# Expert feed-forward stage regrouped from two 512-row units to four 256-row units per chunk, with buffers, counts and host steps resized to match

A Trainium2 kernel in raw Bass, reviewed for correctness before it was run.

## The reference

~~~python
import numpy as np
import jax
import jax.numpy as jnp
def _softmax(x, axis=-1):
    return jax.nn.softmax(x, axis=axis)
def _gelu(x):
    return jax.nn.gelu(x, approximate=True)
def _silu(x):
    return jax.nn.silu(x)
def _sigmoid(x):
    return jax.nn.sigmoid(x)
def _layernorm(x, axis=-1, eps=1e-05):
    m = jnp.mean(x, axis=axis, keepdims=True)
    v = jnp.var(x, axis=axis, keepdims=True)
    return (x - m) / jnp.sqrt(v + eps)
def _scatter_add(tgt, idx, src, axis=0):
    return tgt.at[idx].add(src)
def _segment_sum(src, seg, n):
    return jax.ops.segment_sum(src, seg, n)
kernel_name = 'mk_vit_tower_postln_d1_tok_img256_r4_6442ec'
def setup_inputs(seed: int=0):
    np.random.seed(seed)
    _w = jnp.asarray
    def _rec_inputs():
        import jax
        import jax.numpy as jnp
        _rk = jax.random.key(seed)
        x = -0.000395706 + 0.999959 * jax.random.normal(jax.random.fold_in(_rk, 1), (32, 1, 224, 224), jnp.float32)
        return x
    x = _rec_inputs()
    def _L0_tok_setup():
        import jax, jax.numpy as jnp
        import numpy as np
        IMAGE_SIZE = 224
        PATCH_SIZE = 7
        EMBED_DIM = 64
        NUM_PATCHES = (IMAGE_SIZE // PATCH_SIZE) ** 2
        PATCH_DIM = PATCH_SIZE ** 2
        key = jax.random.key(seed)
        kx, kw, kb, kp = jax.random.split(key, 4)
        x = jax.random.normal(kx, (64, 1, IMAGE_SIZE, IMAGE_SIZE), dtype=jnp.float32)
        bound = 1.0 / np.sqrt(PATCH_DIM)
        W = jax.random.uniform(kw, (EMBED_DIM, PATCH_DIM), minval=-bound, maxval=bound, dtype=jnp.float32)
        b = jax.random.uniform(kb, (EMBED_DIM,), minval=-bound, maxval=bound, dtype=jnp.float32)
        pos = jax.random.uniform(kp, (1, NUM_PATCHES, EMBED_DIM), dtype=jnp.float32)
        return {'x': x, 'W': W, 'b': b, 'pos': pos}
    _L0_tok_all = _L0_tok_setup()
    _L0_tok_in = {k: v for k, v in _L0_tok_all.items() if k in ('W', 'b', 'pos')}
    del _L0_tok_all
    def _L0_attn_setup():
        import jax, jax.numpy as jnp
        import numpy as np
        import math
        B, S, D = (4, 1024, 64)
        key = jax.random.key(seed)
        ks = jax.random.split(key, 9)
        s = 1.0 / math.sqrt(D)
        return {'src': jax.random.normal(ks[0], (B, S, D), dtype=jnp.float32), 'Wq': jax.random.normal(ks[1], (D, D), dtype=jnp.float32) * s, 'bq': jax.random.normal(ks[2], (D,), dtype=jnp.float32) * s, 'Wk': jax.random.normal(ks[3], (D, D), dtype=jnp.float32) * s, 'bk': jax.random.normal(ks[4], (D,), dtype=jnp.float32) * s, 'Wv': jax.random.normal(ks[5], (D, D), dtype=jnp.float32) * s, 'bv': jax.random.normal(ks[6], (D,), dtype=jnp.float32) * s, 'Wo': jax.random.normal(ks[7], (D, D), dtype=jnp.float32) * s, 'bo': jax.random.normal(ks[8], (D,), dtype=jnp.float32) * s}
    _L0_attn_all = _L0_attn_setup()
    _L0_attn_in = {k: v for k, v in _L0_attn_all.items() if k in ('Wq', 'bq', 'Wk', 'bk', 'Wv', 'bv', 'Wo', 'bo')}
    del _L0_attn_all
    def _L0_ffn_setup():
        import math
        import jax, jax.numpy as jnp
        import numpy as np
        CAPACITY_FACTOR = 1.25
        key = jax.random.key(seed)
        ks = jax.random.split(key, 5)
        B, L, D, F, E = (8, 2048, 64, 256, 8)
        h = jax.random.normal(ks[0], (B, L, D), dtype=jnp.float32)
        gate_w = jax.random.normal(ks[1], (D, E), dtype=jnp.float32) * 0.02
        gate_b = jnp.zeros((E,), dtype=jnp.float32)
        w1 = jax.random.normal(ks[2], (E, D, F), dtype=jnp.float32) * (1.0 / math.sqrt(D))
        b1 = jnp.zeros((E, F), dtype=jnp.float32)
        w2 = jax.random.normal(ks[3], (E, F, D), dtype=jnp.float32) * (1.0 / math.sqrt(F))
        b2 = jnp.zeros((E, D), dtype=jnp.float32)
        return {'h': h, 'gate_w': gate_w, 'gate_b': gate_b, 'w1': w1, 'b1': b1, 'w2': w2, 'b2': b2}
    _L0_ffn_all = _L0_ffn_setup()
    _L0_ffn_in = {k: v for k, v in _L0_ffn_all.items() if k in ('gate_w', 'gate_b', 'w1', 'b1', 'w2', 'b2')}
    del _L0_ffn_all
    return {'x': x, 'L0_tok_W': _L0_tok_in['W'], 'L0_tok_b': _L0_tok_in['b'], 'L0_tok_pos': _L0_tok_in['pos'], 'L0_attn_Wq': _L0_attn_in['Wq'], 'L0_attn_bq': _L0_attn_in['bq'], 'L0_attn_Wk': _L0_attn_in['Wk'], 'L0_attn_bk': _L0_attn_in['bk'], 'L0_attn_Wv': _L0_attn_in['Wv'], 'L0_attn_bv': _L0_attn_in['bv'], 'L0_attn_Wo': _L0_attn_in['Wo'], 'L0_attn_bo': _L0_attn_in['bo'], 'L0_ffn_gate_w': _L0_ffn_in['gate_w'], 'L0_ffn_gate_b': _L0_ffn_in['gate_b'], 'L0_ffn_w1': _L0_ffn_in['w1'], 'L0_ffn_b1': _L0_ffn_in['b1'], 'L0_ffn_w2': _L0_ffn_in['w2'], 'L0_ffn_b2': _L0_ffn_in['b2']}
def reference(x, L0_tok_W, L0_tok_b, L0_tok_pos, L0_attn_Wq, L0_attn_bq, L0_attn_Wk, L0_attn_bk, L0_attn_Wv, L0_attn_bv, L0_attn_Wo, L0_attn_bo, L0_ffn_gate_w, L0_ffn_gate_b, L0_ffn_w1, L0_ffn_b1, L0_ffn_w2, L0_ffn_b2):
    import jax
    import jax.numpy as jnp
    def _L0_tok_ref(x, W, b, pos):
        import jax, jax.numpy as jnp
        import numpy as np
        IMAGE_SIZE = 224
        PATCH_SIZE = 7
        EMBED_DIM = 64
        NUM_PATCHES = (IMAGE_SIZE // PATCH_SIZE) ** 2
        PATCH_DIM = PATCH_SIZE ** 2
        B = x.shape[0]
        p = PATCH_SIZE
        n = IMAGE_SIZE // p
        patches = x.reshape(B, n, p, n, p).transpose(0, 1, 3, 2, 4).reshape(B, n * n, p * p)
        out = jnp.einsum('bnd,ed->bne', patches, W) + b + pos
        return out
    def _L0_attn_ref(src, Wq, bq, Wk, bk, Wv, bv, Wo, bo):
        import jax, jax.numpy as jnp
        import numpy as np
        import math
        B, S, D = (4, 1024, 64)
        q = src @ Wq.T + bq
        k = src @ Wk.T + bk
        v = src @ Wv.T + bv
        row_mask = (q[:, :, 0] != 0) & (k[:, :, 0] != 0)
        mask = row_mask[:, :, None]
        scale = 1.0 / math.sqrt(D)
        scores = jnp.einsum('bid,bjd->bij', q, k) * scale
        scores = jnp.where(mask, scores, jnp.float32(-1000000000.0))
        prob = jax.nn.softmax(scores, axis=-1)
        prob = jnp.where(mask, prob, 0.0)
        out = jnp.einsum('bij,bjd->bid', prob, v)
        return out @ Wo.T + bo
    def _L0_ffn_ref(h, gate_w, gate_b, w1, b1, w2, b2):
        import math
        import jax, jax.numpy as jnp
        import numpy as np
        CAPACITY_FACTOR = 1.25
        B, L, D = h.shape
        E = gate_w.shape[1]
        T = B * L
        C = max(1, math.ceil(CAPACITY_FACTOR * T / E))
        x = h.reshape(T, D)
        logits = x @ gate_w + gate_b
        probs = jax.nn.softmax(logits, axis=-1)
        idx = jnp.argmax(probs, axis=-1)
        prb = jnp.take_along_axis(probs, idx[:, None], axis=1)[:, 0]
        one_hot = jax.nn.one_hot(idx, E, dtype=jnp.float32)
        pos = (jnp.cumsum(one_hot, axis=0) * one_hot).sum(-1).astype(jnp.int32) - 1
        kept = pos < C
        pos_safe = jnp.where(kept, pos, C)
        buf = jnp.zeros((E, C, D), dtype=h.dtype).at[idx, pos_safe].set(x, mode='drop')
        hmid = jax.nn.relu(jnp.einsum('ecd,edf->ecf', buf, w1) + b1[:, None, :])
        ybuf = jnp.einsum('ecf,efd->ecd', hmid, w2) + b2[:, None, :]
        pos_g = jnp.minimum(pos, C - 1)
        y_tok = ybuf[idx, pos_g] * (prb * kept)[:, None]
        y = y_tok.reshape(B, L, D)
        y = jnp.nan_to_num(y, nan=0.0, posinf=10000.0, neginf=-10000.0)
        return y
    h = _L0_tok_ref(x, L0_tok_W, L0_tok_b, L0_tok_pos)
    h = _layernorm(h + _L0_attn_ref(h, L0_attn_Wq, L0_attn_bq, L0_attn_Wk, L0_attn_bk, L0_attn_Wv, L0_attn_bv, L0_attn_Wo, L0_attn_bo), axis=-1)
    h = _layernorm(h + _L0_ffn_ref(h, L0_ffn_gate_w, L0_ffn_gate_b, L0_ffn_w1, L0_ffn_b1, L0_ffn_w2, L0_ffn_b2), axis=-1)
    return h
_drawn_inputs = setup_inputs
def setup_inputs(seed=0):
    import zlib
    import numpy as np
    out = dict(_drawn_inputs(seed))
    spreads = {'L0_ffn_gate_b': (0.0, 0.1), 'L0_ffn_b1': (0.0, 0.8), 'L0_ffn_b2': (0.0, 0.8)}
    factors = {'L0_attn_bq': 4.446, 'L0_attn_bk': 8.0}
    for name, (base, spread) in spreads.items():
        noise = np.random.default_rng([zlib.crc32(name.encode()), seed]).standard_normal(out[name].shape)
        drawn = base * np.exp(spread * noise) if base else spread * noise
        out[name] = jnp.asarray(drawn.astype(out[name].dtype))
    for name, factor in factors.items():
        out[name] = (out[name] * factor).astype(out[name].dtype)
    return out
~~~

## The kernel before

This version passed the check below.

Parts that the change does not touch are left out, as marked.

~~~python
from contextlib import ExitStack
import numpy as np
import concourse.bass as bass
from concourse import mybir
F32 = mybir.dt.float32
F32R = mybir.dt.float32r
BF16 = mybir.dt.bfloat16
U32 = mybir.dt.uint32
ALU = mybir.AluOpType
ACT = mybir.ActivationFunctionType
AX = mybir.AxisListType
NB = 32
S = 1024
D = 64
PATCH = 49
P = 128
NT = S // P
T = NB * S
E = 8
FF = 256
CAP = -(-5 * T // (4 * E))
EPS = 1e-5
FAR = float(1 << 20)
FMAX = 3.4028235e38
ROW = D + 2
KTOK = D + 1 + PATCH
KA = D + 1
CG = D + E
GH = CG + 2
GP = D - 1 + GH
GT = CG + 1
HALF = 512
HB = FF // P
W1C = FF + 1
W2C = HB * D + HB
UNIT = 512
UT = UNIT // P
CHR = 2 * UNIT
REGION = T + UNIT
DUMMY = E * REGION
SLOTS = DUMMY + UNIT
BIG = float(1 << 19)
PACK = 1 << 19
NC = (NB * S // UNIT + E) // 2
HOST = [*range(8, NB + 1)]
INSIDE = len(HOST)
def image_of(c):
    if c < INSIDE:
        return (HOST[c] - 3) // 2 * 2
    for n in (NB - 4, NB - 2):
        if c < n - 3:
            return n
    return NB - 1
IMAGE = [image_of(c) for c in range(NC)]
TABLES = sorted(set(IMAGE))
TAKEN = [2 * IMAGE.count(n) for n in TABLES]
STARTS = [sum(TAKEN[:i]) for i in range(len(TABLES))]
UNITS = sum(TAKEN)
LEFT = max(TAKEN)
LAST = IMAGE.index(NB - 1)
NBUF = 3
NOUT = 4
WIDE = (P, P, 1, E, E, NT, E, E * E, LEFT, E, E + 1)
DEEP = (KTOK, D, D, D, E, 1, KA)
def build(nc, x, posT, wqk, wide, deep, w1, w2, out):
    slots = nc.dram_tensor("slots", (SLOTS, ROW), F32, kind="Internal").ap()
    with ExitStack() as ctx:
        def sb(name, shape, dt=F32):
            return ctx.enter_context(nc.sbuf_tensor(name, shape, dt))
        def ps(name, shape):
            return ctx.enter_context(nc.psum_tensor(name, shape, F32))
        def sem(name):
            return ctx.enter_context(nc.semaphore(name))
        def views(tile, widths):
            at, parts = 0, []
            for w in widths:
                parts.append(tile[:, at:at + w])
                at += w
            return parts
        c_wide = sb("c_wide", [P, sum(WIDE)])
        c_deep = sb("c_deep", [D, sum(DEEP)])
        (c_id, c_strict, c_sum, c_desc, c_slot0, c_tok, c_gb, c_tri, c_unit, c_base,
         c_next) = views(c_wide, WIDE)
        w_t, c_centre, w_v, w_oT, w_g, w_bv, w_bl = views(c_deep, DEEP)
# ... lines 85 to 143 left out
        idx = sb("idx", [P, 2, NT], U32)
        rows = sb("rows", [P, 2, NT, ROW])
        t_cnt = sb("t_cnt", [P, E], U32)
        t_f = sb("t_f", [P, E], U32)
# ... lines 148 to 152 left out
        t_da = sb("t_da", [P, E])
        t_rd = sb("t_rd", [P, LEFT, E])
        t_r = sb("t_r", [P, LEFT])
        t_rb = sb("t_rb", [P, LEFT])
        t_m = sb("t_m", [P, E])
        t_l = sb("t_l", [P, E])
        t_x = sb("t_x", [P, E])
        t_up = sb("t_up", [P, E], U32)
        t_s = sb("t_s", [P, E + 1])
        t_ex = sb("t_ex", [P, LEFT])
        t_rc = sb("t_rc", [P, LEFT])
        tab = sb("tab", [P, UNITS], U32)
        b_w1 = sb("b_w1", [P, NBUF, W1C])
        b_w2 = sb("b_w2", [P, NBUF, 2, W2C])
        b_in = sb("b_in", [P, NBUF, 2, UT, ROW])
        b_x = sb("b_x", [P, NBUF, UT, 2 * D])
        b_xT = sb("b_xT", [P, UNIT])
        b_h = sb("b_h", [P, HB, 2, UNIT])
        b_yT = sb("b_yT", [P, UNIT])
        b_eps = sb("b_eps", [P, 1])
        b_p = sb("b_p", [P, NT, D])
        b_fin = sb("b_fin", [P, NT, D], mybir.dt.uint8)
        b_pos = sb("b_pos", [P, NT, D])
        b_neg = sb("b_neg", [P, NT, D])
        b_n = sb("b_n", [P, NT, D])
        b_u = sb("b_u", [P, NT, D])
        b_mu = sb("b_mu", [P, NT])
        b_mm = sb("b_mm", [P, NT])
        b_c = sb("b_c", [P, NT, D])
        b_sq = sb("b_sq", [P, NT, D])
        b_vs = sb("b_vs", [P, NT])
        b_sd = sb("b_sd", [P, NT])
        b_rs = sb("b_rs", [P, NT])
        b_o = sb("b_o", [P, NOUT, NT, D])
        b_ix = sb("b_ix", [P, NOUT, NT], U32)
        p_misc = ps("p_misc", [P, 2, HALF])
        p_sm = ps("p_sm", [P, 2, HALF])
        p_st = ps("p_st", [P, 2, HALF])
        p_u = ps("p_u", [P, 2, HALF])
        def flat(t):
            return t[:, :, :].rearrange("p a b -> p (a b)")
        def tiles(t, w):
            return t[:, :, 0:4 * w].rearrange("p a (t c) -> p a t c", c=w)
        def four(ap):
            return ap.rearrange("p (a t) c -> p a t c", a=2)
        def per_token(ap, n):
            return ap.unsqueeze(2).broadcast_to([P, NT, n])
        def per_column_e(ap, n):
            return ap.unsqueeze(1).broadcast_to([P, n, E])
        def per_column(ap, n):
            return ap.unsqueeze(1).broadcast_to([P, NT, n])
        def unit_rows(at):
            return slots[bass.ds(at, UNIT), :].rearrange("(p j) w -> p j w", j=UT)
        out_rows = out.rearrange("b s d -> (b s) d")
        turned = tiles(p_misc, GT)
        p_pos = p_sm[:, 1, 0:NT * E].rearrange("p (j e) -> p j e", e=E)
        p_cnt = p_sm[:, 1, NT * E:NT * E + E]
        def banks(c):
            if c < INSIDE:
                return p_misc[:, 0, :], (p_misc, p_misc), p_misc[:, 0, :]
            return p_st[:, 0, :], (p_misc, p_u), p_sm[:, 0, :]
        def back_place(c):
            return p_misc[:, 1, :] if c < INSIDE and HOST[c] < NB else p_st[:, 1, :]
        def turned_back(c):
            return back_place(c).rearrange("p (j u d) -> p u j d", j=UT, d=D)
        w_loaded = sem("w_loaded")
        x_loaded = [sem(f"x_loaded{i}") for i in range(2)]
        spread_qk = [sem(f"spread_qk{i}") for i in range(3)]
        spread_r = [sem(f"spread_r{i}") for i in range(2)]
        free_stored = sem("free_stored")
        table_step = sem("table_step")
        table_ready = sem("table_ready")
        scattered = [sem(f"scattered{i}") for i in range(2)]
        const_set = sem("const_set")
        pool_set = sem("pool_set")
        setup_v = sem("setup_v")
        setup_p = sem("setup_p")
# ... lines 230 to 283 left out
        POOL_SET = 2
        GS = 13
        NW = 5
        def of_parity(n, p, per):
            return (per // 2) * n + per - (per // 2) * p
        def run_windows(step, rounds):
# ... lines 290 to 292 left out
            rounds(zip(order[2:], order[1:], order))
        def chunk_of(b):
            return HOST.index(b) if b in HOST else None
        def max_place(n, j):
            return p_st if isinstance(n, int) and n == 0 and j % 2 else p_sm
        def after(eng, s, value):
            if not isinstance(value, int) or value > 0:
# ... lines 300 to 308 left out
        def _(sp):
            for dst, src in ((c_deep[:, :], deep), (w_qk[:, :], wqk), (c_wide[:, :], wide),
                             (xt[0:D, 0, :], posT), (xt[0:D, 1, :], posT)):
                sp.dma_start(dst, src).then_inc(w_loaded, 16)
            for p in range(2):
                sp.dma_start(xt[KA:KTOK, p, :], x[p, :, :]).then_inc(x_loaded[p], 16)
            sp.dma_start(xr[KA:KTOK, :], x[1, :, :]).then_inc(raw_loaded, 16)
            def store_free_rows():
                sp.wait_ge(pool_set, POOL_SET)
                for e in range(E + 1):
                    sp.dma_start(unit_rows(e * REGION), free[:, :, :]).then_inc(free_stored, 16)
            def load_patches(n, p):
                sp.wait_ge(v_done, 2 * n - 2)
                sp.wait_ge(w_loaded, 16 * NW)
                sp.dma_start(xt[KA:KTOK, p, :], x[n, :, :]).then_inc(x_loaded[p], 16)
            def load_chunk(c):
                r = c % NBUF
                sp.wait_ge(table_ready, TABLES.index(IMAGE[c]) + 1)
                at, e = [], []
                for u in range(2):
                    named = sp.value_load(tab[0:1, 2 * c + u:2 * c + u + 1], min_val=0,
                                          max_val=PACK * (E - 1) + DUMMY)
                    at.append((named & (PACK - 1)).with_bounds(min_val=0, max_val=DUMMY))
                    e.append((named >> 19).with_bounds(min_val=0, max_val=E - 1))
                if c == 0:
                    sp.wait_ge(free_stored, 16 * (E + 1))
                for p in range(2):
                    sp.wait_ge(scattered[p], 16 * NT * ((IMAGE[c] + 2 - p) // 2))
                if c >= NBUF:
                    sp.wait_ge(b_u_ready, c - NBUF + 1)
                    sp.wait_ge(b_yT_ready, c - NBUF + 1)
                for u in range(2):
                    sp.dma_start(b_x[:, r, :, u * D:(u + 1) * D], unit_rows(at[u])[:, :, 0:D])\
                        .then_inc(c_loaded[r], 16)
                    sp.dma_start(b_in[:, r, u, :, :], unit_rows(at[u])).then_inc(c_loaded[r], 16)
                    sp.dma_start(b_w1[u * D:(u + 1) * D, r, :], w1[bass.ds(e[u], 1), :, :].rearrange("a k f -> (a k) f"))\
                        .then_inc(c_loaded[r], 16)
                    sp.dma_start(b_w2[:, r, u, :], w2[bass.ds(e[u], 1), :, :].rearrange("a k f -> (a k) f"))\
                        .then_inc(c_loaded[r], 16)
            def step(b, c, third, has):
                par, tri = c % 2, (c + 2) % 3
                if b == 2:
                    store_free_rows()
                if has(2):
                    made, used = sp.lower_val(b + 3), sp.lower_val(NT * b)
                    sp.wait_ge(hi_ready, made)
                    sp.wait_ge(lo_ready, made)
                    if has(-1):
                        sp.wait_ge(st_done, used)
                    for dst, src in ((mQ[tri][0:D, :], hi[par][0:D, :]), (mQ[tri][D:P, :], hi[par][0:D, :]),
                                     (sK[tri][0:D, :], hi[par][D:P, :]), (sK[tri][D:P, :], lo[par][D:P, :])):
                        sp.dma_start(dst.bitcast(F32), src.bitcast(F32)).then_inc(spread_qk[tri], 16)
                if has(4):
                    sp.wait_ge(xl_ready, b + 4)
                    sp.wait_ge(w_loaded, 16 * NW)
                    sp.dma_start(xr[KA:KTOK, :], x[b + 4, :, :]).then_inc(raw_loaded, 16)
                if chunk_of(b + 1) is not None:
                    load_chunk(chunk_of(b + 1))
                if has(3) and has(0):
                    load_patches(b + 3, 1 - par)
                if has(2):
                    if has(0):
                        sp.wait_ge(st_done, NT * b + NT)
                    for dst, src in ((mR[par][0:D, :], lo[par][0:D, :]), (sR[par][0:D, :], hi[par][D:P, :])):
                        sp.dma_start(dst.bitcast(F32), src.bitcast(F32)).then_inc(spread_r[par], 16)
                if has(3) and has(1) and not has(0):
                    load_patches(b + 3, 1 - par)
            def rounds(alone):
                for c in range(INSIDE, NC):
                    load_chunk(c)
            run_windows(step, rounds)
            for r in range(NOUT):
                sp.wait_ge(b_scattered[r], 16 * NT * NC // NOUT)
        @block.tensor
        def _(pe):
            pe.wait_ge(w_loaded, 16 * NW)
            pe.wait_ge(setup_v, 1)
            pe.matmul(p_misc[0:D, 0, 0:D], w_v[:, :], w_oTp[:, :], start=True, stop=True)
            pe.matmul(p_misc[0:D, 1, 0:E], c_centre[:, :], w_g[:, :], start=True, stop=True)
            pe.matmul(p_sm[0:D, 0, 0:1], w_oTp[:, :], w_bv[:, :], start=True, stop=True)\
                .then_inc(setup_p, 1)
            pe.wait_ge(setup_v, 2)
            pe.matmul(p_st[0:KA, 0, 0:CG], w_bl[:, :], w_cg[:, :], start=True, stop=True)
            pe.matmul(p_st[:, 1, 0:CG], w_lj[:, :], w_cg[:, :], start=True, stop=True)\
                .then_inc(setup_p, 1)
            pe.matmul(p_u[0:KTOK, 0, 0:2 * D], w_e[:, :], w_qk[:, :], start=True, stop=True)
            pe.wait_ge(setup_v, 3)
            pe.matmul(p_u[0:KTOK, 1, 0:GP], w_e[:, :], w_all[:, :], start=True, stop=True)\
                .then_inc(setup_p, 1)
            pe.wait_ge(setup_v, 4)
            def qk_product(n, p):
# ... lines 400 to 402 left out
                after(pe, v_ready, 2 * n - 2)
                if chunk_of(n - 3) is not None:
                    pe.wait_ge(b_yT_ready, chunk_of(n - 3) + 1)
                for w, part in ((w_qkh, xh), (w_qkh, xl), (w_qkl, xh)):
                    for a in range(2):
                        last = pe.matmul(p_misc[:, a, :], w[:, :], part[0:KTOK, a * HALF:(a + 1) * HALF],
                                         start=(w is w_qkh and part is xh), stop=(w is w_qkl))
                last.then_inc(qk_done, 1)
            def project(n, p, r, qk_next):
                if r == 0:
                    pe.wait_ge(x_loaded[p], of_parity(n, p, 16))
                    if qk_next:
                        pe.wait_ge(lo_ready, n + 2)
                    after(pe, t_ready, n - 1)
                    if chunk_of(n - 1) is not None:
                        pe.wait_ge(b_xT_ready, chunk_of(n - 1) + 1)
                    if chunk_of(n - 2) is not None:
                        pe.wait_ge(b_p_ready, chunk_of(n - 2) + 1)
                else:
                    pe.wait_ge(v_ready, 2 * n + 1)
                    if chunk_of(n - 1) is not None:
                        pe.wait_ge(b_relu, 2 * HB * (chunk_of(n - 1) + 1))
                for j in range(4):
                    t = 4 * r + j
                    last = pe.matmul(p_misc[:, j // 2, (j % 2) * GP:(j % 2 + 1) * GP],
                                     xt[0:KTOK, p, t * P:(t + 1) * P], w_px[:, :], start=True, stop=True)
                last.then_inc(v_done, 1)
            def max_scores(n, t, nth, j):
                if j == 0:
                    pe.wait_ge(spread_qk[t], 64 * nth + 64)
                    after(pe, shift_ready, n)
                    after(pe, pos_read, n - 2)
                after(pe, max_done, j - 1 if isinstance(n, int) and n == 0 else NT * n + j)
                for a, keys in ((0, sK[t]), (1, hi[n % 2])):
                    h = slice(a * D, (a + 1) * D)
                    last = pe.matmul(max_place(n, j)[:, a, :], mQ[t][h, j * P:(j + 1) * P],
                                     keys[h, a * HALF:(a + 1) * HALF], start=True, stop=True)
                last.then_inc(sm_done, 1)
            def max_turn(n, p):
                wait_apart(pe, max_done, NT * n + NT)
                pe.transpose(p_sm[0:NT, 0, 0:P], mx[:, p, :], c_id[:, :]).then_inc(mt_done, 1)
            def scores(n, p, t, k):
                if k == 0:
# ... lines 446 to 448 left out
                for a in range(2):
                    pe.matmul(p_st[:, a, :], sK[t][:, k * P:(k + 1) * P],
                              mQ[t][:, a * HALF:(a + 1) * HALF], start=True, stop=False)
                for a in range(2):
                    last = pe.matmul(p_st[:, a, :], sR[p][0:D + NT, k * P:(k + 1) * P],
                                     mR[p][0:D + NT, a * HALF:(a + 1) * HALF], start=False, stop=True)
                last.then_inc(st_done, 1)
            def weighted_sum(n, p, r, halves=(0, 1)):
                if r == 0:
# ... lines 458 to 460 left out
                for a in halves:
                    for k in (2 * r, 2 * r + 1):
                        c = D * (k % 2)
                        last = pe.matmul(p_u[c:c + D, a, :], vv[:, p, k, :],
                                         pT[k % 4][:, a * HALF:(a + 1) * HALF],
                                         start=(r == 0), stop=(r == 3))
                if 1 in halves:
                    last.then_inc(pv_done, 1)
            def turn_sums(n, qk_next):
                pe.wait_ge(u_ready, n + 1)
                if qk_next:
                    pe.wait_ge(lo_ready, n + 4)
                else:
                    after(pe, v_ready, 2 * min(n + 2, NB))
                    if chunk_of(n) is not None:
                        pe.wait_ge(b_yT_ready, chunk_of(n) + 1)
                for j in range(NT):
                    last = pe.matmul(p_misc[:, j // 4, (j % 4) * GT:(j % 4 + 1) * GT],
                                     uu[:, j * P:(j + 1) * P], w_j[:, :], start=True, stop=True)
                last.then_inc(turn_done, 1)
            def rows_turn(c):
                r = c % NBUF
                pe.wait_ge(c_loaded[r], 128 * (c // NBUF) + 128)
                if c < INSIDE:
                    pe.wait_ge(t_ready, min(HOST[c], NB))
                elif c == INSIDE:
                    pe.wait_ge(exp_done, NT * NB)
                else:
                    pe.wait_ge(b_xT_ready, c)
                for j in range(UT):
                    last = pe.transpose(banks(c)[0][:, j * P:(j + 1) * P], b_x[:, r, j, :], c_id[:, :])
                last.then_inc(b_t_done, 1)
            def turn_back(c):
                place = back_place(c)
                pe.wait_ge(b_yT_ready, c + 1)
                if c >= 1:
                    pe.wait_ge(b_p_ready, c)
                for j in range(UT):
                    last = pe.transpose(place[:, j * P:(j + 1) * P], b_yT[:, j * P:(j + 1) * P], c_id[:, :])
                last.then_inc(b_back_done, 1)
            def up(c, f):
                r, place = c % NBUF, banks(c)[1][f]
                if f == 0:
                    pe.wait_ge(b_xT_ready, c + 1)
                    if c < INSIDE:
                        pe.wait_ge(v_ready, min(2 * (HOST[c] + 1) + 1, 2 * NB))
                        after(pe, b_p_ready, c)
                    elif c == INSIDE:
                        pe.wait_ge(t_ready, NB)
                if c < INSIDE and f == 1:
                    pe.wait_ge(b_relu, 2 * HB * c + 2)
                if c == INSIDE and f == 1:
                    pe.wait_ge(u_ready, NB)
                if c > INSIDE:
                    pe.wait_ge(b_relu, 2 * HB * (c - 1) + 2 * f + 2)
                for u in range(2):
                    h = slice(u * D, (u + 1) * D)
                    pe.matmul(place[:, u, :], b_w1[h, r, f * P:(f + 1) * P], b_xT[h, :], start=True, stop=True)\
                        .then_inc(b_h_done, 1)
            def down(c):
                r, place = c % NBUF, banks(c)[2]
                pe.wait_ge(b_relu, 2 * HB * (c + 1))
                if c < INSIDE:
                    pe.wait_ge(v_ready, min(2 * (HOST[c] + 1) + 2, 2 * NB))
                elif c == INSIDE:
                    pe.wait_ge(shift_ready, NB)
                if c >= 1:
                    pe.wait_ge(b_yT_ready, c)
                for f in range(HB):
                    for u in range(2):
                        last = pe.matmul(place[u * D:(u + 1) * D, :], b_w2[:, r, u, f * D:(f + 1) * D],
                                         b_h[:, f, u, :], start=(f == 0), stop=(f == HB - 1))
                last.then_inc(b_y_done, 1)
            def positions(n):
                pe.wait_ge(oh_ready, n + 1)
                after(pe, tail_g, GS * n)
                pe.wait_ge(max_done, NT * min(n + 3, NB) if isinstance(n, int) else NT * n + 3 * NT)
                if n in TABLES:
                    pe.matmul(p_cnt, ones16[:, :], acc[:, :], start=True, stop=False)
                    pe.matmul(p_cnt, ones16[:, :], ohs[:, :], start=False, stop=True)
                pe.matmul(p_pos, ones16[:, :], per_column(acc[:, :], E), start=True, stop=False)
                for j in range(NT):
                    pe.matmul(p_pos[:, j:NT, :], id16[:, :],
                              oh[:, j, :].unsqueeze(1).broadcast_to([P, NT - j, E]),
                              start=False, stop=False, skip_group_check=j > 0)
                pe.matmul(p_pos, strict16[:, :], per_column(ohs[:, :], E), start=False, stop=True)\
                    .then_inc(pos_done, 1)
            def step(b, c, third, has):
# ... lines 549 to 556 left out
                for k in range(NT):
# ... lines 558 to 564 left out
                    if k == 2 and has(0):
                        weighted_sum(b, par, 0, (0,))
                    m, back = chunk_of(b), chunk_of(b - 1)
                    if m is not None and k == 2:
                        rows_turn(m)
                    if back is not None and b <= NB and k == 2:
                        pe.wait_ge(t_ready, min(b, NB))
                        turn_back(back)
                    if m is not None and k in (4, 5):
# ... lines 574 to 587 left out
            def rounds(alone):
                for c, back, _ in alone:
                    if c is not None:
                        rows_turn(c)
                    if back is not None:
                        if back == INSIDE - 1:
                            pe.wait_ge(exp_done, NT * NB)
                        turn_back(back)
                    if c is not None:
# ... lines 597 to 601 left out
        def _(act):
            act.wait_ge(const_set, 1)
            act.wait_ge(w_loaded, 16 * NW)
            act.wait_ge(x_loaded[0], 16)
            act.activation(xh[0:KTOK, :], xt[0:KTOK, 0, :], ACT.Copy).then_inc(xh_ready, 1)
            act.wait_ge(setup_v, 4)
            def qk_high(n, p, t, nth):
                act.wait_ge(qk_done, n + 1)
                if not isinstance(n, int) or n >= 2:
                    act.wait_ge(spread_qk[t], 64 * nth + 64)
                    act.wait_ge(spread_r[p], of_parity(n - 2, p, 32))
                    act.wait_ge(sm_done, NT * n - NT)
                act.activation(hi[p][:, :], flat(p_misc), ACT.Copy).then_inc(hi_ready, 1)
            def split_high(n):
                act.wait_ge(raw_loaded, 16 * n)
                act.wait_ge(qk_done, n)
                act.activation(xh[D:KTOK, :], xr[D:KTOK, :], ACT.Copy).then_inc(xh_ready, 1)
            def v_copy(n, p, r):
                act.wait_ge(v_done, 2 * n + r + 1)
# ... lines 621 to 623 left out
                pv = p_misc[:, :, 0:2 * GP].rearrange("p a (t c) -> p a t c", c=GP)
                t = slice(4 * r, 4 * r + 4)
                act.activation(vv[:, p, t, 0:D - 1].rearrange("p (a t) c -> p a t c", a=2),
                               pv[:, :, :, 0:D - 1], ACT.Copy)
                act.activation(hh[:, p, t, :].rearrange("p (a t) c -> p a t c", a=2),
                               pv[:, :, :, D - 1:GP], ACT.Copy).then_inc(v_ready, 1)
            def exponent(n, k):
                act.wait_ge(st_done, NT * n + k + 1)
                after(act, pv_done, 4 * n + k // 2 - 1)
                act.activation(pT[k % 4][:, :], flat(p_st), ACT.Exp).then_inc(exp_done, 1)
            def u_copy(n):
                act.wait_ge(pv_done, 4 * n + 4)
                after(act, turn_done, n)
                act.activation(uu[:, :], flat(p_u), ACT.Copy).then_inc(u_ready, 1)
            def square(n):
                act.wait_ge(uc_ready, n + 1)
                after(act, vs_ready, n)
                act.activation(sq[:, :, :], uc[:, :, 0:D], ACT.Square).then_inc(sq_ready, 1)
            def gate_exp(n):
                act.wait_ge(gap_ready, n + 1)
                after(act, prob_ready, n)
                act.activation(ex[:, :, :], ld[:, :, :], ACT.Exp).then_inc(ex_ready, 1)
            def xT_copy(c):
                act.wait_ge(b_t_done, c + 1)
                if c >= 1:
                    act.wait_ge(b_h_done, 2 * HB * c)
                act.activation(b_xT[:, :], banks(c)[0], ACT.Copy).then_inc(b_xT_ready, 1)
            def rectify(c, f):
                r, place = c % NBUF, banks(c)[1][f]
                if c >= 1:
                    act.wait_ge(b_y_done, c)
                for u in range(2):
                    act.wait_ge(b_h_done, 2 * HB * c + 2 * f + u + 1)
                    act.activation(b_h[:, f, u, :], place[:, u, :], ACT.Relu,
                                   bias=b_w2[:, r, u, HB * D + f:HB * D + f + 1]).then_inc(b_relu, 1)
            def sums_copy(c):
                r = c % NBUF
                act.wait_ge(b_y_done, c + 1)
                if c >= 1:
                    act.wait_ge(b_back_done, c)
                act.activation(b_yT[:, :], banks(c)[2], ACT.Identity, bias=b_w1[:, r, FF:W1C])\
                    .then_inc(b_yT_ready, 1)
            def squares(c):
                act.wait_ge(b_c_ready, c + 1)
                if c >= 1:
                    act.wait_ge(b_vs_ready, c)
                act.activation(b_sq[:, :, :], b_c[:, :, :], ACT.Square).then_inc(b_sq_ready, 1)
            def deviation(c):
                act.wait_ge(b_vs_ready, c + 1)
                if c >= 1:
                    act.wait_ge(b_rs_ready, c)
                act.activation(b_sd[:, :], b_vs[:, :], ACT.Sqrt, bias=b_eps[:, 0:1], scale=1.0 / D)\
                    .then_inc(b_sd_ready, 1)
            def step(b, c, third, has):
                par = c % 2
                q = 1 - par
                m, back, done = chunk_of(b), chunk_of(b - 1), chunk_of(b - 2)
                if has(2):
                    qk_high(b + 2, par, c % 3, third(0))
                for k in range(NT):
                    if k == 1 and has(-1):
                        u_copy(b - 1)
                    if k == 1 and has(3):
                        split_high(b + 3)
                    if done is not None and b <= NB and k == 2:
                        deviation(done)
                    if has(0):
# ... lines 691 to 718 left out
        def _(dve):
# ... lines 720 to 786 left out
            def shift(n, p):
                dve.wait_ge(mt_done, n + 1)
                after(dve, st_done, NT * n - NT)
                dve.tensor_tensor(
                    mR[p][D:D + NT, :].rearrange("p (b c) -> p b c", c=P),
                    p_sm[0:NT, 0, 0:P].unsqueeze(1).broadcast_to([NT, NT, P]),
                    c_neg[:, :].unsqueeze(2).broadcast_to([NT, NT, P]), ALU.mult).then_inc(shift_ready, 1)
            TS = 3
            def attend(n, p):
# ... lines 796 to 806 left out
                dve.tensor_tensor(four(tt[:, :, :]), turned[:, :, :, 0:CG],
                                  four(per_token(rm[:, :], CG)), ALU.mult).then_inc(t_ready, 1)
            def sum_squares(n):
                dve.wait_ge(sq_ready, n + 1)
# ... lines 811 to 866 left out
            def unit_places(n):
# ... lines 868 to 875 left out
                table(dve.tensor_scalar(t_rc[:, 0:k], t_rb[:, 0:k], float(DUMMY), None, ALU.min))
                dve.scalar_tensor_tensor(out=tab[:, at:at + k], in0=t_ex[:, 0:k], scalar=float(PACK),
                                         in1=t_rc[:, 0:k], op0=ALU.mult, op1=ALU.add).then_inc(table_ready, 1)
            def take_units(n):
                rows_taken = float(UNIT * TAKEN[TABLES.index(n)])
                table(dve.tensor_tensor(t_l[:, :], t_c[:, :], t_av[:, :], ALU.subtract))
                table(dve.tensor_scalar(t_m[:, :], t_c[:, :], rows_taken, None, ALU.min))
# ... lines 883 to 885 left out
            def slot_index(n, p):
                dve.wait_ge(pos_done, n + 1)
                if n in TABLES:
                    count_rows()
                gate_step(n, 8, dve.scalar_tensor_tensor(out=kp[:, :, :], in0=p_pos, scalar=float(CAP),
                                                         in1=oh[:, :, :], op0=ALU.is_le, op1=ALU.mult))
                dve.tensor_tensor(pa[:, :, :], p_pos, per_column(c_slot0[:, :], E), ALU.add)\
                    .then_inc(pos_read, 1)
                dve.wait_ge(pos_read, n + 1)
                gate_step(n, 9, dve.tensor_tensor(pc[:, :, :], pa[:, :, :], oh[:, :, :], ALU.mult))
                gate_step(n, 10, dve.tensor_reduce(si[:, :], pc[:, :, :], AX.X, ALU.add))
                gate_step(n, 11, dve.tensor_reduce(kept[:, :], kp[:, :, :], AX.X, ALU.add))
                after(dve, scattered[p], of_parity(n - 2, p, 16 * NT) if n >= 2 else 0)
                dve.tensor_tensor(rows[:, p, :, D], kept[:, :], pr[:, :], ALU.mult).then_inc(prob_ready, 1)
                gate_step(n, 12, dve.tensor_copy(idx[:, p, :], si[:, :]))
                with nc.allow_low_precision("counts up to 256"):
                    gate_step(n, 13, dve.tensor_tensor(acc[:, :], acc[:, :], ohs[:, :], ALU.add))
            def weigh(c):
                r = c % NBUF
                dve.wait_ge(b_back_done, c + 1)
                if c >= 1:
                    dve.wait_ge(b_num_ready, c)
                dve.tensor_tensor(b_p[:, :, :].rearrange("p (u j) d -> p u j d", u=2), turned_back(c),
                                  b_in[:, r, :, :, D].unsqueeze(3).broadcast_to([P, 2, UT, D]), ALU.mult)\
                    .then_inc(b_p_ready, 1)
            def finite(c):
                dve.wait_ge(b_p_ready, c + 1)
                dve.tensor_scalar(b_fin[:, :, :], b_p[:, :, :], 0.0, 0.0, ALU.mult, ALU.is_equal)
                dve.tensor_scalar(b_pos[:, :, :], b_p[:, :, :], 0.0, 1e4, ALU.max, ALU.min)
            def to_numbers(c):
                if c >= 1:
                    dve.wait_ge(b_u_ready, c)
                dve.tensor_scalar(b_neg[:, :, :], b_p[:, :, :], 0.0, -1e4, ALU.min, ALU.max)\
                    .then_inc(b_clip_ready, 1)
                dve.wait_ge(b_clip_ready, c + 1)
                dve.tensor_tensor(b_n[:, :, :], b_pos[:, :, :], b_neg[:, :, :], ALU.add).then_inc(b_n_ready, 1)
                dve.wait_ge(b_n_ready, c + 1)
                dve.copy_predicated(b_n[:, :, :], b_fin[:, :, :], b_p[:, :, :]).then_inc(b_num_ready, 1)
            def residual_sum(c):
                r, o = c % NBUF, c % NOUT
                dve.wait_ge(b_num_ready, c + 1)
                if c >= NOUT:
                    dve.wait_ge(b_scattered[o], 16 * NT * (c // NOUT))
                dve.tensor_copy(b_ix[:, o, :].rearrange("p (u j) -> p u j", u=2), b_in[:, r, :, :, D + 1])
                dve.tensor_tensor(b_u[:, :, :].rearrange("p (u j) d -> p u j d", u=2),
                                  b_n[:, :, :].rearrange("p (u j) d -> p u j d", u=2), b_in[:, r, :, :, 0:D], ALU.add)\
                    .then_inc(b_u_ready, 1)
                dve.wait_ge(b_u_ready, c + 1)
                dve.tensor_reduce(b_mu[:, :], b_u[:, :, :], AX.X, ALU.add).then_inc(b_mu_ready, 1)
            def centre(c):
                dve.wait_ge(b_mu_ready, c + 1)
                dve.tensor_scalar(b_mm[:, :], b_mu[:, :], 1.0 / D, None, ALU.mult).then_inc(b_mm_ready, 1)
                dve.wait_ge(b_mm_ready, c + 1)
                if c >= 1:
# ... lines 940 to 1027 left out
        def _(pool):
            pool.memset(free[:, :, :], 0.0).then_inc(pool_set, 1)
            pool.wait_ge(pool_set, 1)
            pool.memset(free[:, :, D + 1:ROW], FAR).then_inc(pool_set, 1)
            pool.wait_ge(w_loaded, 16 * NW)
            pool.wait_ge(const_set, 2)
# ... lines 1034 to 1037 left out
            PS = 2
# ... lines 1039 to 1068 left out
            def spread_out(c, tiles=range(NT)):
                o = c % NOUT
                pool.wait_ge(b_o_ready, c + 1)
                if c == LAST and 0 in tiles:
                    for i in range(NOUT):
                        pool.wait_ge(b_scattered[i], 16 * NT * len(range(i, LAST, NOUT)))
                for j in tiles:
                    pool.indirect_dma_start(out_rows, bass.IndirectOffsetOnAxis(ap=b_ix[:, o, j:j + 1], axis=0),
                                            b_o[:, o, j, :], None, bounds_check=T - 1,
                                            oob_is_err=False).then_inc(b_scattered[o], 16)
            def step(b, c, third, has):
                par = c % 2
# ... lines 1081 to 1109 left out
_INS = ["x", "posT", "wqk", "wide", "deep", "w1", "w2"]
def kernel(x, L0_tok_W, L0_tok_b, L0_tok_pos, L0_attn_Wq, L0_attn_bq, L0_attn_Wk, L0_attn_bk, L0_attn_Wv,
# ... lines 1112 to 1153 left out
    for name in _INS:
        a = np.ascontiguousarray(arrays[name])
        given[f"in_{name}"] = a
        args.append(nc.dram_tensor(f"in_{name}", a.shape, mybir.dt.from_np(a.dtype), kind="ExternalInput").ap())
    out = nc.dram_tensor("out_0", (NB, S, D), F32, kind="ExternalOutput").ap()
# ... lines 1159 to 1162 left out
~~~

## The change

The expert stage now works in units of 256 rows, so fewer padded rows are computed and the first chunks can start two steps earlier. A chunk still holds 1024 rows, now as two pairs of units, each unit with its own expert weights. The chunk count falls from 36 to 34, 27 of which run inside the attention steps. The weight buffers gain a pair axis, and the matmuls, rectifiers, bias adds and semaphore counts are rewritten per pair.

~~~diff
--- before.py
+++ after.py
@@ -32,29 +32,30 @@
 HALF = 512
 HB = FF // P
 W1C = FF + 1
 W2C = HB * D + HB
-UNIT = 512
+UNIT = 256
 UT = UNIT // P
-CHR = 2 * UNIT
+PAIRS = 2
+CT = PAIRS * UT
 REGION = T + UNIT
 DUMMY = E * REGION
 SLOTS = DUMMY + UNIT
 BIG = float(1 << 19)
 PACK = 1 << 19
-NC = (NB * S // UNIT + E) // 2
-HOST = [*range(8, NB + 1)]
+NC = (NB * S // UNIT + E) // 4
+HOST = [*range(6, NB + 1)]
 INSIDE = len(HOST)
 def image_of(c):
     if c < INSIDE:
         return (HOST[c] - 3) // 2 * 2
     for n in (NB - 4, NB - 2):
-        if c < n - 3:
+        if c < n - 1:
             return n
     return NB - 1
 IMAGE = [image_of(c) for c in range(NC)]
 TABLES = sorted(set(IMAGE))
-TAKEN = [2 * IMAGE.count(n) for n in TABLES]
+TAKEN = [4 * IMAGE.count(n) for n in TABLES]
 STARTS = [sum(TAKEN[:i]) for i in range(len(TABLES))]
 UNITS = sum(TAKEN)
 LEFT = max(TAKEN)
 LAST = IMAGE.index(NB - 1)
@@ -161,15 +162,15 @@
         t_s = sb("t_s", [P, E + 1])
         t_ex = sb("t_ex", [P, LEFT])
         t_rc = sb("t_rc", [P, LEFT])
         tab = sb("tab", [P, UNITS], U32)
-        b_w1 = sb("b_w1", [P, NBUF, W1C])
-        b_w2 = sb("b_w2", [P, NBUF, 2, W2C])
-        b_in = sb("b_in", [P, NBUF, 2, UT, ROW])
-        b_x = sb("b_x", [P, NBUF, UT, 2 * D])
-        b_xT = sb("b_xT", [P, UNIT])
-        b_h = sb("b_h", [P, HB, 2, UNIT])
-        b_yT = sb("b_yT", [P, UNIT])
+        b_w1 = sb("b_w1", [P, NBUF, PAIRS, W1C])
+        b_w2 = sb("b_w2", [P, NBUF, PAIRS, 2, W2C])
+        b_in = sb("b_in", [P, NBUF, 2, CT, ROW])
+        b_x = sb("b_x", [P, NBUF, CT, 2 * D])
+        b_xT = sb("b_xT", [P, PAIRS, UNIT])
+        b_h = sb("b_h", [P, HB, 2, PAIRS, UNIT])
+        b_yT = sb("b_yT", [P, PAIRS, UNIT])
         b_eps = sb("b_eps", [P, 1])
         b_p = sb("b_p", [P, NT, D])
         b_fin = sb("b_fin", [P, NT, D], mybir.dt.uint8)
         b_pos = sb("b_pos", [P, NT, D])
@@ -213,9 +214,9 @@
             return p_st[:, 0, :], (p_misc, p_u), p_sm[:, 0, :]
         def back_place(c):
             return p_misc[:, 1, :] if c < INSIDE and HOST[c] < NB else p_st[:, 1, :]
         def turned_back(c):
-            return back_place(c).rearrange("p (j u d) -> p u j d", j=UT, d=D)
+            return back_place(c).rearrange("p (j u d) -> p u j d", j=CT, d=D)
         w_loaded = sem("w_loaded")
         x_loaded = [sem(f"x_loaded{i}") for i in range(2)]
         spread_qk = [sem(f"spread_qk{i}") for i in range(3)]
         spread_r = [sem(f"spread_r{i}") for i in range(2)]
@@ -324,10 +325,10 @@
             def load_chunk(c):
                 r = c % NBUF
                 sp.wait_ge(table_ready, TABLES.index(IMAGE[c]) + 1)
                 at, e = [], []
-                for u in range(2):
-                    named = sp.value_load(tab[0:1, 2 * c + u:2 * c + u + 1], min_val=0,
+                for u in range(2 * PAIRS):
+                    named = sp.value_load(tab[0:1, 2 * PAIRS * c + u:2 * PAIRS * c + u + 1], min_val=0,
                                           max_val=PACK * (E - 1) + DUMMY)
                     at.append((named & (PACK - 1)).with_bounds(min_val=0, max_val=DUMMY))
                     e.append((named >> 19).with_bounds(min_val=0, max_val=E - 1))
                 if c == 0:
@@ -336,15 +337,17 @@
                     sp.wait_ge(scattered[p], 16 * NT * ((IMAGE[c] + 2 - p) // 2))
                 if c >= NBUF:
                     sp.wait_ge(b_u_ready, c - NBUF + 1)
                     sp.wait_ge(b_yT_ready, c - NBUF + 1)
-                for u in range(2):
-                    sp.dma_start(b_x[:, r, :, u * D:(u + 1) * D], unit_rows(at[u])[:, :, 0:D])\
+                for k in range(2 * PAIRS):
+                    v, u = k // 2, k % 2
+                    t = slice(v * UT, (v + 1) * UT)
+                    sp.dma_start(b_x[:, r, t, u * D:(u + 1) * D], unit_rows(at[k])[:, :, 0:D])\
                         .then_inc(c_loaded[r], 16)
-                    sp.dma_start(b_in[:, r, u, :, :], unit_rows(at[u])).then_inc(c_loaded[r], 16)
-                    sp.dma_start(b_w1[u * D:(u + 1) * D, r, :], w1[bass.ds(e[u], 1), :, :].rearrange("a k f -> (a k) f"))\
-                        .then_inc(c_loaded[r], 16)
-                    sp.dma_start(b_w2[:, r, u, :], w2[bass.ds(e[u], 1), :, :].rearrange("a k f -> (a k) f"))\
+                    sp.dma_start(b_in[:, r, u, t, :], unit_rows(at[k])).then_inc(c_loaded[r], 16)
+                    sp.dma_start(b_w1[u * D:(u + 1) * D, r, v, :],
+                                 w1[bass.ds(e[k], 1), :, :].rearrange("a k f -> (a k) f")).then_inc(c_loaded[r], 16)
+                    sp.dma_start(b_w2[:, r, v, u, :], w2[bass.ds(e[k], 1), :, :].rearrange("a k f -> (a k) f"))\
                         .then_inc(c_loaded[r], 16)
             def step(b, c, third, has):
                 par, tri = c % 2, (c + 2) % 3
                 if b == 2:
@@ -377,9 +380,9 @@
                 for c in range(INSIDE, NC):
                     load_chunk(c)
             run_windows(step, rounds)
             for r in range(NOUT):
-                sp.wait_ge(b_scattered[r], 16 * NT * NC // NOUT)
+                sp.wait_ge(b_scattered[r], 16 * NT * len(range(r, NC, NOUT)))
         @block.tensor
         def _(pe):
             pe.wait_ge(w_loaded, 16 * NW)
             pe.wait_ge(setup_v, 1)
@@ -420,9 +423,9 @@
                         pe.wait_ge(b_p_ready, chunk_of(n - 2) + 1)
                 else:
                     pe.wait_ge(v_ready, 2 * n + 1)
                     if chunk_of(n - 1) is not None:
-                        pe.wait_ge(b_relu, 2 * HB * (chunk_of(n - 1) + 1))
+                        pe.wait_ge(b_relu, 2 * PAIRS * HB * (chunk_of(n - 1) + 1))
                 for j in range(4):
                     t = 4 * r + j
                     last = pe.matmul(p_misc[:, j // 2, (j % 2) * GP:(j % 2 + 1) * GP],
                                      xt[0:KTOK, p, t * P:(t + 1) * P], w_px[:, :], start=True, stop=True)
@@ -479,25 +482,25 @@
                                      uu[:, j * P:(j + 1) * P], w_j[:, :], start=True, stop=True)
                 last.then_inc(turn_done, 1)
             def rows_turn(c):
                 r = c % NBUF
-                pe.wait_ge(c_loaded[r], 128 * (c // NBUF) + 128)
+                pe.wait_ge(c_loaded[r], 128 * PAIRS * (c // NBUF + 1))
                 if c < INSIDE:
                     pe.wait_ge(t_ready, min(HOST[c], NB))
                 elif c == INSIDE:
                     pe.wait_ge(exp_done, NT * NB)
                 else:
                     pe.wait_ge(b_xT_ready, c)
-                for j in range(UT):
+                for j in range(CT):
                     last = pe.transpose(banks(c)[0][:, j * P:(j + 1) * P], b_x[:, r, j, :], c_id[:, :])
                 last.then_inc(b_t_done, 1)
             def turn_back(c):
                 place = back_place(c)
                 pe.wait_ge(b_yT_ready, c + 1)
                 if c >= 1:
                     pe.wait_ge(b_p_ready, c)
-                for j in range(UT):
-                    last = pe.transpose(place[:, j * P:(j + 1) * P], b_yT[:, j * P:(j + 1) * P], c_id[:, :])
+                for j in range(CT):
+                    last = pe.transpose(place[:, j * P:(j + 1) * P], b_yT[:, j // UT, j % UT * P:(j % UT + 1) * P], c_id[:, :])
                 last.then_inc(b_back_done, 1)
             def up(c, f):
                 r, place = c % NBUF, banks(c)[1][f]
                 if f == 0:
@@ -507,30 +510,33 @@
                         after(pe, b_p_ready, c)
                     elif c == INSIDE:
                         pe.wait_ge(t_ready, NB)
                 if c < INSIDE and f == 1:
-                    pe.wait_ge(b_relu, 2 * HB * c + 2)
+                    pe.wait_ge(b_relu, 2 * PAIRS * HB * c + 2 * PAIRS)
                 if c == INSIDE and f == 1:
                     pe.wait_ge(u_ready, NB)
                 if c > INSIDE:
-                    pe.wait_ge(b_relu, 2 * HB * (c - 1) + 2 * f + 2)
-                for u in range(2):
-                    h = slice(u * D, (u + 1) * D)
-                    pe.matmul(place[:, u, :], b_w1[h, r, f * P:(f + 1) * P], b_xT[h, :], start=True, stop=True)\
-                        .then_inc(b_h_done, 1)
+                    pe.wait_ge(b_relu, 2 * PAIRS * HB * (c - 1) + 2 * PAIRS * (f + 1))
+                for v in range(PAIRS):
+                    for u in range(2):
+                        h = slice(u * D, (u + 1) * D)
+                        pe.matmul(place[:, u, v * UNIT:(v + 1) * UNIT], b_w1[h, r, v, f * P:(f + 1) * P],
+                                  b_xT[h, v, :], start=True, stop=True).then_inc(b_h_done, 1)
             def down(c):
                 r, place = c % NBUF, banks(c)[2]
-                pe.wait_ge(b_relu, 2 * HB * (c + 1))
+                pe.wait_ge(b_relu, 2 * PAIRS * HB * (c + 1))
                 if c < INSIDE:
                     pe.wait_ge(v_ready, min(2 * (HOST[c] + 1) + 2, 2 * NB))
                 elif c == INSIDE:
                     pe.wait_ge(shift_ready, NB)
                 if c >= 1:
                     pe.wait_ge(b_yT_ready, c)
-                for f in range(HB):
-                    for u in range(2):
-                        last = pe.matmul(place[u * D:(u + 1) * D, :], b_w2[:, r, u, f * D:(f + 1) * D],
-                                         b_h[:, f, u, :], start=(f == 0), stop=(f == HB - 1))
+                for v in range(PAIRS):
+                    for f in range(HB):
+                        for u in range(2):
+                            last = pe.matmul(place[u * D:(u + 1) * D, v * UNIT:(v + 1) * UNIT],
+                                             b_w2[:, r, v, u, f * D:(f + 1) * D], b_h[:, f, u, v, :],
+                                             start=(f == 0), stop=(f == HB - 1))
                 last.then_inc(b_y_done, 1)
             def positions(n):
                 pe.wait_ge(oh_ready, n + 1)
                 after(pe, tail_g, GS * n)
@@ -645,25 +651,28 @@
                 act.activation(ex[:, :, :], ld[:, :, :], ACT.Exp).then_inc(ex_ready, 1)
             def xT_copy(c):
                 act.wait_ge(b_t_done, c + 1)
                 if c >= 1:
-                    act.wait_ge(b_h_done, 2 * HB * c)
-                act.activation(b_xT[:, :], banks(c)[0], ACT.Copy).then_inc(b_xT_ready, 1)
+                    act.wait_ge(b_h_done, 2 * PAIRS * HB * c)
+                act.activation(b_xT[:, :, :].rearrange("p v r -> p (v r)"), banks(c)[0], ACT.Copy)\
+                    .then_inc(b_xT_ready, 1)
             def rectify(c, f):
                 r, place = c % NBUF, banks(c)[1][f]
                 if c >= 1:
                     act.wait_ge(b_y_done, c)
-                for u in range(2):
-                    act.wait_ge(b_h_done, 2 * HB * c + 2 * f + u + 1)
-                    act.activation(b_h[:, f, u, :], place[:, u, :], ACT.Relu,
-                                   bias=b_w2[:, r, u, HB * D + f:HB * D + f + 1]).then_inc(b_relu, 1)
+                for v in range(PAIRS):
+                    for u in range(2):
+                        act.wait_ge(b_h_done, 2 * PAIRS * (HB * c + f) + 2 * v + u + 1)
+                        act.activation(b_h[:, f, u, v, :], place[:, u, v * UNIT:(v + 1) * UNIT], ACT.Relu,
+                                       bias=b_w2[:, r, v, u, HB * D + f:HB * D + f + 1]).then_inc(b_relu, 1)
             def sums_copy(c):
                 r = c % NBUF
                 act.wait_ge(b_y_done, c + 1)
                 if c >= 1:
                     act.wait_ge(b_back_done, c)
-                act.activation(b_yT[:, :], banks(c)[2], ACT.Identity, bias=b_w1[:, r, FF:W1C])\
-                    .then_inc(b_yT_ready, 1)
+                act.activation(b_yT[:, 0, :], banks(c)[2][:, 0:UNIT], ACT.Identity, bias=b_w1[:, r, 0, FF:W1C])
+                act.activation(b_yT[:, 1, :], banks(c)[2][:, UNIT:2 * UNIT], ACT.Identity,
+                               bias=b_w1[:, r, 1, FF:W1C]).then_inc(b_yT_ready, 1)
             def squares(c):
                 act.wait_ge(b_c_ready, c + 1)
                 if c >= 1:
                     act.wait_ge(b_vs_ready, c)
@@ -905,9 +914,9 @@
                 dve.wait_ge(b_back_done, c + 1)
                 if c >= 1:
                     dve.wait_ge(b_num_ready, c)
                 dve.tensor_tensor(b_p[:, :, :].rearrange("p (u j) d -> p u j d", u=2), turned_back(c),
-                                  b_in[:, r, :, :, D].unsqueeze(3).broadcast_to([P, 2, UT, D]), ALU.mult)\
+                                  b_in[:, r, :, :, D].unsqueeze(3).broadcast_to([P, 2, CT, D]), ALU.mult)\
                     .then_inc(b_p_ready, 1)
             def finite(c):
                 dve.wait_ge(b_p_ready, c + 1)
                 dve.tensor_scalar(b_fin[:, :, :], b_p[:, :, :], 0.0, 0.0, ALU.mult, ALU.is_equal)
~~~

## The check

The check is the build for the chip, then a run in the instruction-level simulator with its race detector on. The run must end, and the outputs must be finite and agree with the reference within bounds. The ways it can end:

A. it passes
B. a data race: two accesses to the same memory (SBUF, PSUM or DRAM) that nothing orders, a PSUM bank conflict among them
C. a semaphore race: a wait that different increments can meet, or an increment or clear that is not ordered with a wait and can change what the wait sees
D. deadlock or hang: instructions wait on each other for ever, whether the build finds the cycle, the simulator stops, or the run times out
E. NaN or inf turns up in an output or on the way
F. wrong values: finite, but they differ from the reference by more than the check allows
G. a read of memory that was never written or still holds another tile's data, or an access out of bounds
H. the build refuses the kernel: no space, an operand or instruction that the hardware rules do not allow, or a check of the builder such as low-precision accumulation
I. the chip stops the program with an error

## The review, before the run

**Chunk plan.** `NC = (128 + 8) // 4 = 34` and `INSIDE = 27`. After image n, at least 4(n+1) − 7 full units exist.
- n=2 guarantees 5, and 4 are taken.
- n=4 guarantees 13, and 12 are taken.
- n=28 guarantees 109, and 108 are taken.
- n=30 guarantees 117, and 116 are taken.

The last table has 20 places. The 3072 rows left over eight experts need at most 19, so the plan is safe. The largest packed name is 7·2^19 + 264192, below 2^24, so it is exact in fp32.

**Host steps.** `image_of` keeps `(HOST[c] - 3) // 2 * 2`. A load at step b therefore still needs image b−2 or b−3. No new circular wait appears with SP, Pool or DVE.

**Loads.** Each chunk issues 4 units × 4 DMAs × 16 = 256, matching `128 * PAIRS * (c // NBUF + 1)`. Reuse of a slot is held by `b_u_ready` and `b_yT_ready` at `c - NBUF + 1`. The slices `b_x[:, r, t, ...]` and `b_in[:, r, u, t, :]` are [128, 2, ·], matching `unit_rows` with `UT = 2`.

**Layout.** Column j·128 + p of the transpose lands in `b_xT[:, v, :]` with v = j // 2. `turn_back` reads `b_yT[:, j // UT, ...]` in the same order. `turned_back` and `weigh` use `CT = 4`. This is consistent.

**Semaphore totals.** `b_h_done` and `b_relu` both rise by 8 per chunk. The waits in `project`, `down`, `xT_copy` and `up` use `2 * PAIRS * HB`. The final `b_scattered` waits count 9, 9, 8, 8 chunks. All agree.

**PSUM in `down`.** The groups for v=0 finish both f steps before v=1 starts. The second `start` clears written bits only over finished sums. `sums_copy` waits for all eight matmuls, and its two activations are in order before `b_yT_ready`. This is safe.

**PSUM in `up` against `rectify`: least trusted.** Each u has one 2 KiB bank, `place[:, u, :]`. PE writes in the order (v0,u0) bank 0, (v0,u1) bank 1, (v1,u0) bank 0, (v1,u1) bank 1, with no wait inside the loop. Each matmul increments `b_h_done`.

ACT waits `b_h_done, 2 * PAIRS * (HB * c + f) + 2 * v + u + 1`. For c=0, f=0, v=0, u=0 that value is 1. ACT then reads `place[:, 0, 0:256]` on all 128 partitions. PE is still free to run its third matmul, which writes `place[:, 0, 256:512]` in the same bank and the same quadrants. The fourth matmul meets the read of (v0,u1) in bank 1 in the same way.

Nothing makes PE wait for that read. The `b_relu` waits stand only at the start of `up(c, f)` and concern earlier work.

In the old form the only other matmul of the call wrote the other bank, so a wait for u+1 was enough. The columns here are disjoint, but the Trainium skill's PSUM page sets the hazard by bank and quadrant: a TensorE write beside a ScalarE read there is a collision even at disjoint columns. ACT would have to wait for both v of a bank, or PE would have to wait for the first pair's rectifier. The surrounding code keeps to banks: `max_scores` waits `max_done`, and `turn_back` takes the other bank of `p_misc`.

**Space.** `b_w1` and `b_w2` grow by about 6.2 KB per partition together. A rough sum of the buffers leaves room, though part of the list is not shown.

**Hidden lines.** `CHR` is removed and no shown line uses it. The table arithmetic is assumed to use `UNIT`. Some residual risk remains.

**Numerics.** Sums and dtypes are unchanged.

Chances: A 0.17, B 0.68, C 0.02, D 0.03, E 0.01, F 0.04, G 0.01, H 0.03, I 0.01.

Forecast: B

## The result

The version failed with a data race.

~~~text
PsumBankConflict: PSUM bank conflict (core 0): Activation READ(p_misc) and the earlier PE WRITE(p_misc) both use PSUM bank 0, partitions 0-31, and nothing orders them: the earlier instruction is PE instruction #669 and engine Activation is only synchronized with PE instructions through #667. Two engines may not access one 2048-byte PSUM bank within the same 32-partition quadrant at the same time, reads included and whether or not their bytes overlap (here partitions 0-127 on PE and 0-127 on Activation): the bank is one single-ported RAM per partition and the hardware does not arbitrate. On trn2 the NEFF runs to completion and NRT reports TRAINIUM_NC_ERROR_TYPE_PSUM_COLLISION (NRT_EXEC_COMPLETED_WITH_ERR, code 1004), a colliding read can return corrupted data and a colliding Activation or DVE write is mostly dropped; measured for every pairing of a PE write, an Activation read or write and a DVE read or write in one block, clean across quadrants and across banks. Order the two with a semaphore wait, or put them on different banks. (neuron-cc's scheduler fences such pairs, in a pass concourse does not run; Tile serializes the accesses to each PSUM bank.)
Prior Instruction I-5645 :  PE Matmult out=[dt.float32@p_misc_set+256:[[1024, 128], [1, 256]]] in=[dt.float32@b_xT_set+256:[[512, 64], [1, 256]], dt.float32@b_w1_set+257:[[1542, 64], [1, 128]]] start_tensor_calc=True stop_tensor_calc=True tile_size=(64, 128) tile_position=(0, 0)  update:S[b_h_done]++1
Current Instruction I-10827 : ACT Activation wait:S[b_h_done]>=1 out=[dt.float32@b_h_set:[[2048, 128], [1, 256]]] in=[dt.float32@p_misc_set:[[1024, 128], [1, 256]], dt.float32@b_w2_set+128:[[1560, 128], [1, 1]], 1, 0] func=ActivationFunctionType.Relu  update:S[b_relu]++1
~~~

## The repair

A later version passed the same check. Against the failing version:

~~~diff
--- before.py
+++ after.py
@@ -653,21 +653,21 @@
                 act.wait_ge(b_t_done, c + 1)
                 if c >= 1:
                     act.wait_ge(b_h_done, 2 * PAIRS * HB * c)
                 act.activation(b_xT[:, :, :].rearrange("p v r -> p (v r)"), banks(c)[0], ACT.Copy)\
                     .then_inc(b_xT_ready, 1)
             def rectify(c, f):
                 r, place = c % NBUF, banks(c)[1][f]
                 if c >= 1:
                     act.wait_ge(b_y_done, c)
-                for v in range(PAIRS):
-                    for u in range(2):
-                        act.wait_ge(b_h_done, 2 * PAIRS * (HB * c + f) + 2 * v + u + 1)
+                for u in range(2):
+                    act.wait_ge(b_h_done, 2 * PAIRS * (HB * c + f) + 2 * (PAIRS - 1) + u + 1)
+                    for v in range(PAIRS):
                         act.activation(b_h[:, f, u, v, :], place[:, u, v * UNIT:(v + 1) * UNIT], ACT.Relu,
                                        bias=b_w2[:, r, v, u, HB * D + f:HB * D + f + 1]).then_inc(b_relu, 1)
             def sums_copy(c):
                 r = c % NBUF
                 act.wait_ge(b_y_done, c + 1)
                 if c >= 1:
                     act.wait_ge(b_back_done, c)
                 act.activation(b_yT[:, 0, :], banks(c)[2][:, 0:UNIT], ACT.Identity, bias=b_w1[:, r, 0, FF:W1C])
                 act.activation(b_yT[:, 1, :], banks(c)[2][:, UNIT:2 * UNIT], ACT.Identity,
~~~

## Why

The fault lies between the loop of `up` and the waits of `rectify`. Each `place[:, u, :]` is one PSUM bank of 512 fp32 columns. Before the change, one matmul filled that bank. Now two do, because `for v in range(PAIRS): for u in range(2):` writes `place[:, u, v * UNIT:(v + 1) * UNIT]`. For chunk 0, f=0, with `p_misc` as the place, the order on PE is:

- matmul 1 (v0,u0): bank 0, columns 0–255, `b_h_done` becomes 1
- matmul 2 (v0,u1): bank 1, columns 0–255, becomes 2
- matmul 3 (v1,u0): bank 0, columns 256–511, becomes 3
- matmul 4 (v1,u1): bank 1, columns 256–511, becomes 4

PE meets no wait inside this loop.

ACT waits with `act.wait_ge(b_h_done, 2 * PAIRS * (HB * c + f) + 2 * v + u + 1)`. At c=0, f=0, v=0, u=0 the value is 1. That covers matmul 1 only, so ACT may read bank 0 while matmul 3 writes its other half.

The tool message fits this trip exactly.
- The PE instruction writes `p_misc_set+256` from `b_xT_set+256` and `b_w1_set+257`. With `W1C` = 257 that is slot 0, v=1, f=0, and the 64 input partitions at tile position (0, 0) give u=0.
- The ACT instruction waits for `S[b_h_done]>=1`, reads `p_misc_set` from 0, writes `b_h_set` from 0 and takes its bias at `b_w2_set+128`, which is v=0, u=0, f=0.
- "only synchronized with PE instructions through #667" against #669 is the gap between matmul 1 and matmul 3.

The bytes are disjoint, but the bank and the quadrants are shared.

The old wait, `2 * HB * c + 2 * f + u + 1`, was sound. After the first matmul the only one left in that call wrote the other bank.

The repair changes only `rectify`. It makes u the outer loop and waits once per bank: `2 * PAIRS * (HB * c + f) + 2 * (PAIRS - 1) + u + 1`. At c=0, f=0 that is 3 for bank 0 and 4 for bank 1. The value 3 means matmul 3 is complete, so both writers of bank 0 are finished. Matmul 4 may still run, but it writes bank 1. The new wait value is what orders the reads, since it covers the whole bank. The loop order lets one wait serve both reads of a bank, and drains that bank before turning to the next.

This is a cure. The read is now ordered after every write that `up(c, f)` makes to the bank. The reordering disturbs no shown consumer, because `b_relu` still rises by four per f and `project`, `down` and `up` wait for whole groups of four. The repair leaves the order of matmuls in `up` as it was. It also leaves `down` and `sums_copy` alone, where `b_y_done` rises only after all eight matmuls.

The repaired version passed, so the regrouping, the chunk plan, the new layouts and the other resized counts were not at fault under this check. The message names one pair only. By the same arithmetic the read of (v0,u1) stood against matmul 4, and later chunks had the same gap, but the run reported neither.

## On a chip

Yes, it can do harm on a chip. The Trainium skill's PSUM page reports that a TensorE write beside a ScalarE read in one bank and quadrant raises a collision error even at disjoint columns, with status 1004 and mostly wrong data for the reader, here the hidden activations. This kernel was not run on a chip, so how often the two would overlap is not shown.

## The review in hindsight

The review forecast B and named the pair that the tool reported. The deciding step was to list PE's four matmuls by bank and put a number on the first wait: "For c=0, f=0, v=0, u=0 that value is 1." From there it saw that the third matmul still writes `place[:, 0, 256:512]`, the very write in the message.

It did not stop at "The columns here are disjoint", but judged the hazard by bank and quadrant. It also checked that "The `b_relu` waits stand only at the start of `up(c, f)`", which ruled out that PE was held back until the rectifier had read.

One of its two proposed remedies, "wait for both v of a bank", is the one the repair took. The places it marked safe (chunk plan, layouts, semaphore totals, `down`) stand unchanged in the version that passed. No real flaw shows.

## What to carry to other kernels

When one matmul per PSUM bank is split into several over its columns, look again at every wait that lets another engine read that bank. Unless the writer waits for that read before it writes the same quadrants of the bank again, the wait must count the last of these writes to them, not the write that made the columns being read. List the writer's instructions in issue order with bank and semaphore value, and compare each reader's wait with the last entry for its bank. A wait rescaled to the new count can total correctly and still come too early.
